# A change to a kernel

A Trainium2 kernel in raw Bass. Each change is traced through the code before it is run; then its result is given, and at the end why.

## The inputs

From the reference program:

~~~python
kernel_name = 'mk_sandwich_d1_jaxref_r4_d31c33'
~~~

The reference program's inputs, by name, type and shape:

~~~text
L0_attn_x: float32 [1, 2048, 1024]
L0_attn_Wq: float32 [1024, 1024]
L0_attn_Wkv: float32 [1024, 512]
L0_attn_Wo: float32 [1024, 1024]
L0_attn_bo: float32 [1024]
L0_ffn_gate_Wq: int32 [2752, 512]
L0_ffn_up_Wq: int32 [2752, 512]
L0_ffn_down_Wq: int32 [1024, 1376]
L0_ffn_gate_scale: float32 [2752, 16]
L0_ffn_gate_zero: float32 [2752, 16]
L0_ffn_up_scale: float32 [2752, 16]
L0_ffn_up_zero: float32 [2752, 16]
L0_ffn_down_scale: float32 [1024, 43]
L0_ffn_down_zero: float32 [1024, 43]
~~~

## The kernel

This version passes the check below. Parts that the changes do not touch are left out, as marked.

~~~python
from contextlib import ExitStack
import concourse.bass as bass
from concourse import mybir
P = 128
BANK = 512
F32, F16, BF16, I32 = mybir.dt.float32, mybir.dt.float16, mybir.dt.bfloat16, mybir.dt.int32
ALU = mybir.AluOpType
ACT = mybir.ActivationFunctionType
AX = mybir.AxisListType
# ... lines 10 to 15 stand in the diff
QS = 16.0
CS = 64.0
HS = 16.0
MS = QS * QS
MASKED = -1.0e30
LEAST = -3.0e38
def build_constants(nc, ident, identb, causal, ones, sem):
    zeroed, made = sem("consts_zeroed"), sem("consts_made")
    with nc.Block() as block:
        @block.gpsimd
        def _(pool):
# ... lines 27 to 36 left out
class RowNorm:
    def __init__(self, nc, ctx, sem, name, in_scale, out_scale):
        self.nc = nc
        self.keep, self.root_scale = in_scale ** -2, (in_scale / out_scale) ** 2
        sb = lambda n, s: ctx.enter_context(nc.sbuf_tensor(f"{name}_{n}", s, F32))
        self.stats, self.mv = sb("stats", [P, 2, 2, 6]), sb("mv", [P, 2, 2])
        self.var, self.root, self.rstd = sb("var", [P, 2]), sb("root", [P, 2]), sb("rstd", [P, 2])
        self.stats_done, self.stats_seen, self.aggr_done, self.var_done, self.root_done, self.rstd_done = (
            sem(f"{name}_{n}") for n in
            ("stats_done", "stats_seen", "aggr_done", "var_done", "root_done", "rstd_done"))
    def on_vector(self, dve, r, wait_source, source, target, done, halves=None):
        nc = self.nc
        for s in range(2):
            wait_source(s)
            rows = source(s)
            half = rows.shape[-1] // 2
            nc.vector.bn_stats(self.stats[:, s, 0, :], rows[:, 0:half])
            nc.vector.bn_stats(self.stats[:, s, 1, :], rows[:, half:]).then_inc(self.stats_done, 1)
# ... lines 55 to 74 left out
def project_qk(nc, x, wq, wkv, ident, x_hi, x_lo, w_hi, w_lo, wv_hi, wv_lo, qk_hi, qk_lo, sem):
    T, D = x.shape
    KC = D // P
    QK = qk_hi.shape[0]
    NB, TILES, COLS = T // BANK, BANK // P, QK // P
    VC = wv_hi.shape[2]
    RING = 5
    WBUF = 4
# ... lines 83 to 86 left out
    w_loaded = [sem(f"b_w_loaded{s}") for s in range(WBUF)]
    w_cut_hi, w_cut_lo = sem("b_w_cut_hi"), sem("b_w_cut_lo")
    norm_done, turned, x_cut_hi, x_cut_lo = (sem("b_" + n) for n in ("norm_done", "turned", "x_cut_hi", "x_cut_lo"))
    product, hi_done, lo_done = sem("b_product"), sem("b_hi_done"), sem("b_lo_done")
    hi_stored = [sem(f"b_hi_stored{b}") for b in range(RING)]
    lo_stored = [sem(f"b_lo_stored{b}") for b in range(RING)]
    out_scale = QS / (XS * WS)
    with ExitStack() as ctx:
        sb = lambda n, s, d=F32: ctx.enter_context(nc.sbuf_tensor("b_" + n, s, d))
# ... lines 96 to 118 left out
        def _(sp):
            def load_tile(b, s):
                sp.dma_start(X[:, s, :], x[bass.ds((TILES * b + s) * P, P), :]).then_inc(x_loaded[s], 16)
            def body(b, first, last):
# ... lines 123 to 126 left out
                for c in range(COLS):
                    r = c % RING
                    sp.wait_ge(hi_done, COLS * b + c + 1)
                    sp.dma_start(qk_hi[c * P:(c + 1) * P, bass.ds(b * BANK, BANK)], HI[:, r, :]
                                 ).then_inc(hi_stored[r], 16)
                    sp.wait_ge(lo_done, COLS * b + c + 1)
                    sp.dma_start(qk_lo[c * P:(c + 1) * P, bass.ds(b * BANK, BANK)], LO[:, r, :]
                                 ).then_inc(lo_stored[r], 16)
            for s in range(TILES):
                load_tile(0, s)
            for i in range(KC):
                if i >= WBUF:
                    sp.wait_ge(w_cut_lo, 3 * (i - WBUF) + 3)
                sp.dma_start(W[:, i % WBUF, 0:D], wq[i * P:(i + 1) * P, :]).then_inc(w_loaded[i % WBUF], 16)
                sp.dma_start(W[:, i % WBUF, D:], wkv[i * P:(i + 1) * P, :]).then_inc(w_loaded[i % WBUF], 16)
            all_blocks(sp, body)
            for r in range(RING):
                sp.wait_ge(hi_stored[r], 16 * 2 * NB)
                sp.wait_ge(lo_stored[r], 16 * 2 * NB)
        @block.tensor
        def _(pe):
# ... lines 148 to 157 left out
            def column_chunk(b, c, k):
                wh, wl = (w[:, k, c * P:(c + 1) * P] for w in (w_hi, w_lo))
# ... lines 160 to 164 left out
            def body(b, first, last):
                pe.wait_ge(x_cut_lo, TILES * b + TILES)
                if first:
                    for k in range(KC):
                        pe.wait_ge(w_cut_lo, 3 * k + 3)
                        for c in range(RING):
                            done = column_chunk(b, c, k)
                            if k == KC - 1:
                                done.then_inc(product, 1)
                for c in range(COLS):
                    if not (first and c < RING):
# ... lines 176 to 178 left out
                        done.then_inc(product, 1)
# ... lines 180 to 185 left out
        def _(act):
# ... lines 187 to 190 left out
            def body(b, first, last):
                for c in range(COLS):
                    if not (first and c < RING):
                        act.wait_ge(hi_stored[c % RING], 16 * (2 * b + c // RING))
                    act.wait_ge(product, COLS * b + c + 1)
# ... lines 196 to 206 left out
            for i in range(KC):
                act.wait_ge(w_loaded[i % WBUF], 32 * (i // WBUF) + 32)
                nc.scalar.activation(w_hi[:, i, 0:D], W[:, i % WBUF, 0:D], ACT.Copy, scale=WS).then_inc(w_cut_hi, 1)
# ... lines 210 to 214 left out
        def _(dve):
# ... lines 216 to 223 left out
            def body(b, first, last):
                for c in range(COLS):
                    if not (first and c < RING):
                        dve.wait_ge(lo_stored[c % RING], 16 * (2 * b + c // RING))
# ... lines 228 to 248 left out
def attend(nc, x_hi, x_lo, wv_hi, wv_lo, qk_hi, qk_lo, v_sb, ident, identb, causal, ones, c_hi, c_lo, sem):
    T = qk_hi.shape[1]
    D = c_hi.shape[1] * P
    HD = D // HEADS
    NT, NB, REP = T // P, T // BANK, HEADS // GROUPS
    TPB = BANK // P
    STACK = 3 * HD
    RING = 5
# ... lines 257 to 268 left out
    STEPS = len(steps)
# ... lines 270 to 280 left out
    assert sorted((t, u) for parts in visits for t, u, _, _ in parts) == [
        (t, u) for t in range(NT) for u in range(t // TPB + 1)]
# ... lines 283 to 292 left out
    for b in range(NB):
        first, last = first_of[b], last_of[b]
# ... lines 295 to 304 left out
    for n, (_, a, c, _, _) in enumerate(sums):
# ... lines 306 to 322 left out
    with ExitStack() as ctx:
        sb = lambda n, s, d=F32: ctx.enter_context(nc.sbuf_tensor("c_" + n, s, d))
# ... lines 325 to 336 left out
        def prob(g, s, lo, hi):
            slot = REP * ((STEPS * g + s) % RING)
            return PROB[:, slot:slot + REP, lo:hi]
        @block.sync
        def _(sp):
            def load_stack(g):
                buf = g % 2
                krows = slice(D + g * HD, D + (g + 1) * HD)
                for row, (qs, ks) in enumerate(((qk_hi, qk_hi), (qk_lo, qk_hi), (qk_hi, qk_lo))):
                    part = slice(row * HD, (row + 1) * HD)
                    for h in range(REP):
                        sp.dma_start(Q[part, buf, :, h, :],
                                     qs[g * P + h * HD:g * P + (h + 1) * HD, :].rearrange("d (b t) -> d b t", t=BANK)
                                     ).then_inc(stack_loaded[buf], 16)
                    sp.dma_start(K[part, buf], ks[krows, :]).then_inc(stack_loaded[buf], 16)
            def load_heads(g):
                buf = g % 2
                sp.dma_start(QH[:, buf, :], qk_hi[g * P:(g + 1) * P, :]).then_inc(heads_loaded[buf], 16)
                for h in range(REP):
                    sp.dma_start(KH[h * HD:(h + 1) * HD, buf, :], qk_hi[D + g * HD:D + (g + 1) * HD, :]
                                 ).then_inc(heads_loaded[buf], 16)
# ... lines 358 to 385 left out
        def _(pe):
            def visit(g, v):
                buf, parts = g % 2, visits[v]
                diagonal = [(t, u, w, at) for t, u, w, at in parts if u == t // TPB]
                def buffer_free(half):
                    if g or v:
                        pe.wait_ge(maxed, 2 * (VISITS * g + v) - 1 + half)
# ... lines 393 to 398 left out
                for half in range(2):
                    if not diagonal:
                        buffer_free(half)
                    for h in (2 * half, 2 * half + 1):
                        rows = slice(h * HD, (h + 1) * HD)
# ... lines 404 to 422 left out
            def scores(g, s, heads):
                b, parts = steps[s]
# ... lines 425 to 437 left out
            def products(g, s):
                b, parts = steps[s]
# ... lines 440 to 448 left out
            def sums_after(g, s):
                for n, (b, a, c, half, place) in enumerate(sums):
# ... lines 451 to 456 left out
                    else:
                        pe.wait_ge(added, 2 * (len(pairs) * g + pairs.index((a, c))) + half + 1)
# ... lines 459 to 464 left out
            def half_value_tile(i, half):
                if half == 0 and i >= 2:
                    pe.wait_ge(v_done, i - 1)
                KC = x_hi.shape[1]
# ... lines 469 to 524 left out
        def _(act):
# ... lines 526 to 553 left out
        def _(dve):
            def visit(g, v):
                for half in range(2):
                    heads = slice(2 * half, 2 * half + 2)
                    dve.wait_ge(unit_done, 2 * (VISITS * g + v) + half + 1)
# ... lines 559 to 585 left out
            def invert_piece(g, b, i):
# ... lines 587 to 590 left out
                else:
# ... lines 592 to 596 left out
                    nc.vector.transpose(R[:, :], RT[:].rearrange("p (c o) -> p c o", o=1)
                                        .broadcast_to([P, BANK // HD, HD])).then_inc(spread, 1)
# ... lines 599 to 621 left out
        def _(pool):
# ... lines 623 to 638 left out
            def add_pair(g, a, c):
                pool.wait_ge(pv_done, STEPS * g + a + 1)
                pool.wait_ge(exp_done, REP * (STEPS * g + c + 1))
                if len(steps[c][1]) == 1:
                    for half in range(2):
                        add(g, a, c, half * HALF, (half + 1) * HALF, 0).then_inc(added, 1)
# ... lines 645 to 661 left out
def project_context(nc, c_hi, c_lo, wo, bo, x, x1_dram, ident, x2_hi, x2_lo, sem):
    KC, T = c_hi.shape[1], c_hi.shape[2]
    D = KC * P
    PAIRS = T // P // 2
# ... lines 666 to 670 left out
    with ExitStack() as ctx:
        sb = lambda n, s, d=F32: ctx.enter_context(nc.sbuf_tensor("d_" + n, s, d))
# ... lines 673 to 677 left out
        YP = ctx.enter_context(nc.psum_tensor("d_yp", [P, 2, D], F32))
# ... lines 679 to 685 left out
        def _(sp):
# ... lines 687 to 689 left out
            def store_rows(i):
                for s in range(2):
                    sp.wait_ge(x1_done, 2 * i + s + 1)
                    sp.dma_start(x1_dram[tokens(i, s), :], X1[:, s, :]).then_inc(x1_stored[s], 16)
            for k in range(KC):
                sp.dma_start(raw[k], wo[k * P:(k + 1) * P, :]).then_inc(wo_loaded[k], 16)
            sp.dma_start(BO[:], bo.rearrange("(o n) -> o n", o=1).broadcast_to([P, D])).then_inc(bo_loaded, 16)
# ... lines 697 to 704 left out
        def _(pe):
# ... lines 706 to 712 left out
            def product(i, s):
# ... lines 714 to 739 left out
        def _(dve):
# ... lines 741 to 744 left out
            def cut_turned(i):
                for s in range(2):
                    dve.wait_ge(hi_done, 2 * i + s + 1)
                    nc.vector.tensor_tensor(x2_lo[:, :, tokens(i, s)], XT[:, s, :].rearrange("p (c t) -> p c t", t=P),
                                            x2_hi[:, :, tokens(i, s)], ALU.subtract).then_inc(lo_done, 1)
# ... lines 750 to 774 left out
        def _(act):
            def cut_turned(i):
                for s in range(2):
                    act.wait_ge(turned, 2 * i + s + 1)
                    nc.scalar.activation(x2_hi[:, :, tokens(i, s)], XT[:, s, :].rearrange("p (c t) -> p c t", t=P),
# ... lines 780 to 791 left out
        def _(pool):
            def residual(i, first):
                for s in range(2):
                    if not first:
                        pool.wait_ge(x1_stored[s], 16 * i)
                    pool.wait_ge(x_loaded[s], 16 * i + 16)
                    pool.wait_ge(y_normed, 2 * i + s + 1)
                    nc.gpsimd.tensor_tensor(X1[:, s, :], X[:, s, :], Y[:, s, :], ALU.add).then_inc(x1_done, 1)
# ... lines 800 to 806 stand in the diff
    inter = quantised[0][0].shape[1]
    FULL, REST = inter // P, inter % P
    RUN = QGROUP // 2
    JC = D // 2 // P
    assert FULL % 4 == 1 and REST == QGROUP and NB == 4 and D == 2 * BANK and JC == 4
    GATE, UP, DOWN = range(3)
# ... lines 813 to 815 left out
    pairs = [("gate", 0), ("up", 0), ("rest", FULL), ("gate", 2), ("up", 2)]
    pairs += [(kind, c) for c in range(4, FULL - 1, 2) for kind in ("gate", "up")] + [("both", FULL - 1)]
    PAIRS = len(pairs)
    units = [(q, p) for q in range(PAIRS) for p in range(NB // 2)]
    def role(q):
        return pairs[q][0]
    def tasks_of(q):
        role_, c = pairs[q]
# ... lines 824 to 830 stand in the diff
    def put(u, task):
        beside.setdefault(u, []).append(len(tasks))
        tasks.append(task)
    for u in units:
        q, p = u
# ... lines 836 to 839 left out
        for place in places:
            number = sum(1 for t in tasks if t[2] == DOWN)
            if number < len(downs):
                down_in.setdefault(u, []).append(number)
                put(u, (None, place, DOWN, number))
    assert sum(1 for t in tasks if t[2] == DOWN) == len(downs)
    unit_of = {k: u for u, ks in beside.items() for k in ks}
    down_task = [k for k, t in enumerate(tasks) if t[2] == DOWN]
    def fast(q):
        return q >= PLAIN
    def products(q):
        if role(q) == "rest":
            return ["1", "2"]
        if fast(q):
            return ["P1", "P6", "P7", "P5", "P2", "P4", "P3"]
        return ["12", "22", "11", "21"] if q == PLAIN - 1 else ["11", "12", "21", "22"]
    def tiles(q):
        return ["22", "11", "21", "12"] if fast(q) else products(q)
    def silus(q):
        return {"gate": tiles(q), "up": [], "both": ["11", "12"], "rest": tiles(q)}[role(q)]
    def hs(q):
        return {"gate": [], "up": tiles(q), "both": ["21", "22"], "rest": tiles(q)}[role(q)]
# ... lines 862 to 867 left out
    product_no, silu_no, h_no, join_no = (numbered(f) for f in (products, silus, hs, joins))
# ... lines 869 to 873 left out
    def last_reader(u, name):
        q, _ = u
# ... lines 876 to 882 left out
    def silu_of(q, name):
        if role(q) == "up":
            return q - 1, name
        return (q, {"21": "11", "22": "12"}[name]) if role(q) == "both" else (q, name)
    slot_user, silu_waits = {}, {}
    for u in units:
        q, p = u
        for name in silus(q):
            silu_waits[u + (name,)] = slot_user.get((p, silu_slot(name)))
        for name in hs(q):
            slot_user[p, silu_slot(silu_of(q, name)[1])] = h_no[u + (name,)]
    def output(q, name):
        if role(q) == "up":
            return pairs[q][1] + int(name[0]) - 1, int(name[1]) - 1
        return pairs[q][1], int(name[-1]) - 1
    def rows_of_words(task):
        _, _, kind, at = task
        if kind != DOWN or downs[at][0] < FULL // 2:
            return P, 2
        return (P, 1) if downs[at][0] == FULL // 2 else (REST, 1)
    def unpacks(task):
# ... lines 904 to 906 left out
        return [(slice(0, 3 * RUN), 0, False), (slice(3 * RUN, P), 0, True)] if n == P else [(slice(0, REST), 0, True)]
    def down_loads(number):
        m = downs[number][0]
        if m < FULL // 2:
            return [(0, P, m * P)]
        if m == FULL // 2:
            return [(0, 3 * RUN, m * P), (3 * RUN, RUN, m * P)]
# ... lines 914 to 920 stand in the diff
                   (3, 0): [(1, 0), (1, 1)], (3, 1): [(1, 2), (1, 3)]}
    T_MADE = 3 * 2 * JC
    raw_loaded = [sem(f"e_raw_loaded{s}") for s in range(2)]
    unpacked, shifted, scaled, summed = (sem(f"e_{n}") for n in ("unpacked", "shifted", "scaled", "summed"))
    cut_hi, cut_lo = sem("e_cut_hi"), sem("e_cut_lo")
    down_hi, down_lo, down_hi_stored, down_lo_stored = (
        sem(f"e_down_{n}") for n in ("hi", "lo", "hi_stored", "lo_stored"))
    product, copied, joined, silu_done = (sem(f"e_{n}") for n in ("product", "copied", "joined", "silu_done"))
    h_done, hi_done, lo_done = (sem(f"e_{n}") for n in ("h_done", "hi_done", "lo_done"))
    hi_stored, lo_stored = ([sem(f"e_{n}_stored{s}") for s in range(2)] for n in ("hi", "lo"))
    t_part, t_made, t3_part, t3_made, t_cut_hi, t_cut_lo = (
        sem(f"e_{n}") for n in ("t_part", "t_made", "t3_part", "t3_made", "t_cut_hi", "t_cut_lo"))
    counter = {"silu": silu_done, "h": h_done, "join": joined, "copy": copied}
    with ExitStack() as ctx:
        sb = lambda n, s, d=F32: ctx.enter_context(nc.sbuf_tensor("e_" + n, s, d))
        RAW, NIBBLES = sb("raw", [P, 2, BANK], I32), sb("nibbles", [P, 2, BANK], I32)
# ... lines 937 to 943 stand in the diff
        HH, HL = sb("hh", [P, 2, BANK], F16), sb("hl", [P, 2, BANK], F16)
        PS = ctx.enter_context(nc.psum_tensor("e_ps", [P, 8, BANK], F32))
        block = ctx.enter_context(nc.Block())
        P1, U2, U3 = (SUMS[:, i, :] for i in range(3))
        A11, A12, S3, A22, S1, S2, S4 = range(7)
        def cut_of(name, q, w):
            if name == "S":
                return w[:, q % 2, S1:S4 + 1, :], S[:]
            i = ("W1", "W2").index(name)
            return w[:, q % 2, 2 * i:2 * i + 2, :], W[:, i]
        def rows_of(x, p, half, block_of):
            tok = slice((2 * p + block_of) * BANK, (2 * p + block_of + 1) * BANK)
            return x[:, half * JC:(half + 1) * JC, tok]
# ... lines 957 to 963 stand in the diff
            return S[:, j % 2 * 2, :] if p else (U2, U3)[j % 2]
        def t_no(p, i, j):
            return 3 * (JC * p + j) + i if i < 4 else T_MADE + JC * p + j + 1
        def t_made_no(p, i, j):
            return 2 * (JC * p + j) + i if i < 3 else 2 * 2 * JC + JC * p + j + 1
        def height(q):
            return REST if role(q) == "rest" else P
        def bank(u, name):
            return PS[:, bank_of[u + (name,)], :]
        def summed_in(u, name):
# ... lines 974 to 976 left out
            return H[:, (h_no[u + (name,)] - 1) % 2, :]
        def tile_of(u, name):
            if not fast(u[0]):
                return bank(u, name), product, product_no[u + (name,)]
            return summed_in(u, name), joined, join_no[u + (name,)]
        @block.sync
        def _(sp):
            def load(k):
                slot = k % 2
                if k >= 2:
                    sp.wait_ge(scaled, k - 1)
                _, _, kind, at = tasks[k]
                if kind == DOWN:
                    words, scales, zeros = quantised[DOWN]
                    half = downs[at][1]
                    cols = slice(half * BANK, (half + 1) * BANK)
                    for first, n, row in down_loads(at):
                        g = row // RUN
# ... lines 995 to 1005 stand in the diff
                                 words.rearrange("(j p) i -> p j i", p=P)[:, :, at * P:(at + 1) * P]
                                 ).then_inc(raw_loaded[slot], 16)
                    for table, dst in ((zeros, ZEROS), (scales, SCALES)):
                        sp.dma_start(dst[:, slot, :], table[:, at * BANK:(at + 1) * BANK].unsqueeze(0)
                                     .broadcast_to([RUN, P // RUN, BANK])).then_inc(raw_loaded[slot], 16)
                else:
                    for of in (GATE, UP):
                        words, scales, zeros = quantised[of]
                        into = slice(of * REST, (of + 1) * REST)
                        sp.dma_start(RAW[:, slot, :].rearrange("p (j i) -> p j i", j=JC)[:, :, into],
                                     words.rearrange("(j p) i -> p j i", p=P)[:, :, at * P:]
                                     ).then_inc(raw_loaded[slot], 16)
                        for j in range(JC):
                            col = at * BANK + j * REST
                            for table, dst in ((zeros, ZEROS), (scales, SCALES)):
                                sp.dma_start(dst[:, slot, j * P + into.start:j * P + into.stop],
                                             table[:, col:col + REST].unsqueeze(0).broadcast_to([RUN, P // RUN, REST])
                                             ).then_inc(raw_loaded[slot], 16)
            def store_down(number):
                m, half = downs[number]
                n, planes = rows_of_words(tasks[down_task[number]])
                c = 2 * m if planes == 2 else FULL - 1 + m - FULL // 2
                cols = slice(half * BANK, (half + 1) * BANK)
                for buf, done, dram, stored in ((DH, down_hi, wd_hi, down_hi_stored), (DL, down_lo, wd_lo, down_lo_stored)):
                    sp.wait_ge(done, number + 1)
                    sp.dma_start(dram[c * P:c * P + n * planes, cols].rearrange("(c p) d -> p c d", c=planes),
                                 buf[0:n, 0:planes, :]).then_inc(stored, 16)
            for k in range(AT_START + 2):
                load(k)
            for u in units:
# ... lines 1036 to 1045 stand in the diff
                    at = slice((2 * p + half) * BANK, (2 * p + half + 1) * BANK)
                    sp.wait_ge(hi_done, i + 1)
# ... lines 1048 to 1058 stand in the diff
            def bank_free(u, name):
                at = bank_of[u + (name,)]
                if at in readers:
                    signal, value = readers[at]
                    pe.wait_ge(counter[signal], value)
                readers[at] = last_reader(u, name)
            def quarter(u, name, slot, rows, first, last):
                out, (xh, xl), s = bank(u, name), rows, u[0] % 2
                for j in range(JC):
                    wh, wl = (w[:, s, slot, j * P:(j + 1) * P] for w in (w_hi, w_lo))
                    nc.tensor.matmul(out, wh, xh[:, j, :], start=(first and j == 0), stop=False)
                    nc.tensor.matmul(out, wh, xl[:, j, :], start=False, stop=False)
                    done = nc.tensor.matmul(out, wl, xh[:, j, :], start=False, stop=(last and j == JC - 1))
                return done
            def plain(u):
                q, p = u
                for name in products(q):
                    bank_free(u, name)
                    row, col = (0, int(name) - 1) if len(name) == 1 else (int(name[0]) - 1, int(name[1]) - 1)
                    if row:
                        pe.wait_ge(cut_lo, cut_no[q, "W2"])
                    quarter(u, name, (A11, S3)[row], b_of(p, 0, col), True, False)
                    quarter(u, name, (A12, A22)[row], b_of(p, 1, col), False, True).then_inc(product, 1)
            def strassen(u):
                q, p = u
                steps = (("P1", None, A11, b_of(p, 0, 0)), ("P6", "S", S2, t_of(p, 2)), ("P7", "W2", S3, t_of(p, 3)),
                         ("P5", None, S1, t_of(p, 1)), ("P2", None, A12, b_of(p, 1, 0)), ("P4", None, A22, t_of(p, 4)),
                         ("P3", None, S4, b_of(p, 1, 1)))
                for name, weights, slot, rows in steps:
                    bank_free(u, name)
                    if weights:
                        pe.wait_ge(cut_lo, cut_no[q, weights])
                    if q == PLAIN and name == "P6":
                        pe.wait_ge(t_cut_lo, t_no(p, 3, JC - 1))
                    if q == PLAIN and name == "P4":
                        pe.wait_ge(t_cut_lo, t_no(p, 4, JC - 1))
                    quarter(u, name, slot, rows, True, True).then_inc(product, 1)
# ... lines 1096 to 1099 left out
        def _(dve):
            def unpack(k):
# ... lines 1102 to 1105 left out
                dve.wait_ge(raw_loaded[slot], loaded_by(k))
# ... lines 1107 to 1123 left out
            def cut_down(number):
                n, planes = rows_of_words(tasks[down_task[number]])
                i = tasks[down_task[number]][1]
                dve.wait_ge(down_hi, number + 1)
                if number:
                    dve.wait_ge(down_lo_stored, 16 * number)
                nc.vector.scalar_tensor_tensor(DL[0:n, 0:planes, :], W[0:n, i, 0:planes, :], WS, DH[0:n, 0:planes, :],
                                               ALU.mult, ALU.subtract).then_inc(down_lo, 1)
            def cut(q, name):
                dve.wait_ge(cut_hi, cut_no[q, name])
                (lo, of), (hi, _) = cut_of(name, q, w_lo), cut_of(name, q, w_hi)
                nc.vector.scalar_tensor_tensor(lo, of, GS, hi, ALU.mult, ALU.subtract).then_inc(cut_lo, 1)
            def make_t1_t2(p, j):
# ... lines 1137 to 1139 left out
                parts = 3 * (JC * p + j)
# ... lines 1141 to 1144 left out
                dve.wait_ge(t_part, parts + 2)
# ... lines 1146 to 1148 left out
                dve.wait_ge(t_part, parts + 3)
# ... lines 1150 to 1160 left out
            def make_t4(p, j):
                (b21, l21), (c2, d2) = ((hi[:, j, :], lo[:, j, :]) for hi, lo in (b_of(p, 1, 0), t_of(p, 2)))
                t4, other = t_sum(p, 4, j), S[:, 1, :] if p else P1
                parts = 3 * 2 * JC + 2 * (JC * p + j)
                dve.wait_ge(t_cut_lo, t_no(p, 4, j) - 2 if j >= 2 else t_no(0, 4, JC - 1) if p else T_MADE)
# ... lines 1166 to 1171 left out
                dve.wait_ge(t_part, parts + 2)
# ... lines 1173 to 1177 left out
            def gated(u, name):
# ... lines 1179 to 1182 left out
                of, signal, value = tile_of(u, name)
# ... lines 1184 to 1187 left out
                dve.wait_ge(signal, value)
                up = of[n:2 * n, :] if role(q) == "rest" else of
                nc.vector.scalar_tensor_tensor(H[0:n, i % 2, :], up, HS * in_scale, SILU[0:n, p, silu_slot(gate_name), :],
                                               ALU.mult, ALU.mult).then_inc(h_done, 1)
            def join(u, name):
                q, p = u
                no = join_no[u + (name,)]
                of, with_, out = {"U2": ("P6", P1, U2), "U3": ("P7", U2, U3), "22": ("P5", U3, None),
# ... lines 1196 to 1202 left out
                if name in ("U2", "U3") and u == (PLAIN, 0):
                    dve.wait_ge(t_cut_lo, t_no(0, 4, JC - 1))
                if out is None:
# ... lines 1206 to 1208 left out
                    if key in h_no and h_no[key] > 2:
                        dve.wait_ge(lo_done, h_no[key] - 2)
                dve.wait_ge(product, product_no[u + (of,)])
                nc.vector.tensor_tensor(out, bank(u, of), with_, ALU.add).then_inc(joined, 1)
# ... lines 1213 to 1294 left out
        def _(act):
            def cut(q, name):
                hi, of = cut_of(name, q, w_hi)
# ... lines 1298 to 1301 left out
                else:
                    act.wait_ge(scaled, task_no[q, ("W1", "W2").index(name)] + 1)
                nc.scalar.activation(hi, of, ACT.Copy, scale=GS).then_inc(cut_hi, 1)
            def cut_down(number):
# ... lines 1306 to 1308 left out
                if number:
                    act.wait_ge(down_hi_stored, 16 * number)
                    act.wait_ge(down_lo, number)
                nc.scalar.activation(DH[0:n, 0:planes, :], W[0:n, tasks[k][1], 0:planes, :], ACT.Copy, scale=WS
                                     ).then_inc(down_hi, 1)
            def cut_t(p, i, j):
                hi, _ = t_of(p, i)
                if i == 3:
                    act.wait_ge(t3_made, JC * p + j + 1)
                else:
                    act.wait_ge(t_made, t_made_no(p, i, j))
                if i == 4:
                    act.wait_ge(product, product_no[PLAIN - 1, p, "22"])
                nc.scalar.activation(hi[:, j, :], t_sum(p, i, j), ACT.Copy).then_inc(t_cut_hi, 1)
            def silu(u, name):
# ... lines 1324 to 1326 left out
                of, signal, value = tile_of(u, name)
# ... lines 1328 to 1330 left out
                act.wait_ge(signal, value)
                nc.scalar.activation(SILU[0:n, p, silu_slot(name), :], of[0:n, :], ACT.Silu, scale=in_scale
                                     ).then_inc(silu_done, 1)
            def lead(u, name):
                q, _ = u
# ... lines 1336 to 1338 left out
                if i >= 2:
                    act.wait_ge(hi_stored[i % 2], 16 * (i // 2))
# ... lines 1341 to 1378 left out
            def strassen(u):
# ... lines 1380 to 1382 left out
                act.wait_ge(t_cut_lo, t_no(0, 4, JC - 1))
                act.wait_ge(product, product_no[u + ("P1",)])
# ... lines 1385 to 1417 left out
        def _(pool):
# ... lines 1419 to 1424 left out
            def sums(q):
# ... lines 1426 to 1430 left out
                if q == PLAIN + 1:
                    pool.wait_ge(t_cut_lo, t_no(1, 4, JC - 1))
# ... lines 1433 to 1440 left out
            def trail(u, name):
                q, _ = u
                n, i = height(q), h_no[u + (name,)] - 1
                if i >= 2:
                    pool.wait_ge(lo_stored[i % 2], 16 * (i // 2))
# ... lines 1446 to 1450 left out
            for u in units:
                q, p = u
                for k in beside.get(u, []):
                    scale(k)
                if p and q + 1 < PAIRS and fast(q + 1):
# ... lines 1456 to 1462 stand in the diff
    CHUNKS = FULL + 1
# ... lines 1464 to 1470 stand in the diff
    stored = [sem(f"f_stored{u}") for u in range(2)]
# ... lines 1472 to 1478 stand in the diff
        norm = RowNorm(nc, ctx, sem, "f_norm", HS * WS, 1.0)
        YP = ctx.enter_context(nc.psum_tensor("f_yp", [P, 2, 2, D], F32))
# ... lines 1481 to 1486 stand in the diff
                for buf, src in ((H_HI, h_hi), (H_LO, h_lo)):
                    sp.dma_start(buf[:, u, 0:FULL, :], src[0:FULL * P, rows(i, u)].rearrange("(c p) t -> p c t", p=P)
                                 ).then_inc(h_loaded[u], 16)
                    sp.dma_start(buf[0:REST, u, FULL, :], src[FULL * P:, rows(i, u)]).then_inc(h_loaded[u], 16)
            def load_x(i, u):
                sp.dma_start(X[:, u], x1_dram[rows(i, u), :].rearrange("(s p) d -> p s d", p=P)
                             ).then_inc(x_loaded[u], 16)
# ... lines 1494 to 1503 stand in the diff
                                         ).then_inc(part_loaded[i], 16)
            for u in range(2):
                load_x(0, u)
            with sp.Fori(0, ROUNDS - 1) as i:
                for u in range(2):
                    sp.wait_ge(product, 4 * i + 2 * u + 2)
                    load_h(i + 1, u)
                    store(i, u)
                    load_x(i + 1, u)
            for u in range(2):
                store(ROUNDS - 1, u)
            for u in range(2):
# ... lines 1516 to 1531 stand in the diff
                for c in range(APART):
# ... lines 1533 to 1545 stand in the diff
                for u in range(2):
                    pe.wait_ge(h_loaded[u], 64 * i)
# ... lines 1548 to 1554 stand in the diff
            def normalise(i, u, first):
                if not first:
                    dve.wait_ge(stored[u], 16 * i)
                norm.on_vector(dve, 2 * i + u, lambda s: dve.wait_ge(product, 4 * i + 2 * u + s + 1),
                               lambda s: YP[:, u, s, :], lambda s: Z[:, u, s, :], normed)
            normalise(0, 0, True)
            normalise(0, 1, True)
            with dve.Fori(1, ROUNDS) as i:
                for u in range(2):
# ... lines 1564 to 1583 stand in the diff
                for u in range(2):
                    pool.wait_ge(x_loaded[u], 16 * i + 16)
                    for s in range(2):
                        pool.wait_ge(normed, 4 * i + 2 * u + s + 1)
                        nc.gpsimd.tensor_tensor(Z[:, u, s, :], X[:, u, s, :], Z[:, u, s, :], ALU.add
                                                ).then_inc(added, 1)
def sandwich_layer(nc, x, wq, wkv, wo, bo, gate_q, up_q, down_q, gate_s, gate_z, up_s, up_z,
                   down_s, down_z, out):
    T, D = x.shape
    NT, KC = T // P, D // P
    VC = wkv.shape[1] // 2
    QK = D + VC
    inter = gate_q.shape[1]
    qk_hi, qk_lo = (nc.dram_tensor(n, (QK, T), F16).ap() for n in ("qk_hi", "qk_lo"))
    h_hi, h_lo = (nc.dram_tensor(n, (inter, T), F16).ap() for n in ("h_hi", "h_lo"))
    wd_hi, wd_lo = (nc.dram_tensor(n, (inter, D), F16).ap() for n in ("wd_hi", "wd_lo"))
    x1_dram = nc.dram_tensor("x1_dram", (T, D), F32).ap()
    with ExitStack() as whole:
        def sem(name):
            return whole.enter_context(nc.semaphore(name))
        def tensor(stack, name, shape, dtype, side="left"):
            return stack.enter_context(nc.sbuf_tensor(name, shape, dtype, side=side))
        ident, identb = tensor(whole, "ident", [P, P], F32), tensor(whole, "identb", [P, P], BF16)
        causal, ones = tensor(whole, "causal", [P, P], BF16), tensor(whole, "ones", [P, D // HEADS], F32)
        build_constants(nc, ident, identb, causal, ones, sem)
        with ExitStack() as context:
            c_hi, c_lo = (tensor(context, n, [P, KC, T], F16) for n in ("c_hi", "c_lo"))
            with ExitStack() as attention:
                v_sb = tensor(attention, "v_sb", [P, NT, VC], F32, "right")
                wv_hi, wv_lo = (tensor(attention, n, [P, KC, VC], F16, "right") for n in ("wv_hi", "wv_lo"))
                with ExitStack() as stage:
                    w_hi, w_lo = (tensor(stage, n, [P, KC, QK], F16) for n in ("w_hi", "w_lo"))
                    project_qk(nc, x, wq, wkv, ident, c_hi, c_lo, w_hi, w_lo, wv_hi, wv_lo, qk_hi, qk_lo, sem)
                attend(nc, c_hi, c_lo, wv_hi, wv_lo, qk_hi, qk_lo, v_sb, ident, identb, causal, ones, c_hi, c_lo, sem)
# ... lines 1618 to 1627 stand in the diff
def by_turns(rows):
    full = rows // P * P
    return [at + r * (P // RUNS) + q for at in range(0, full, P) for q in range(P // RUNS) for r in range(RUNS)] + list(
        range(full, rows))
def even_then_odd(rows):
    words = by_turns(rows // 2)
    return [2 * w + odd for at in range(0, rows // 2, P) for odd in range(2) for w in words[at:at + P]]
def by_run(table):
    inter = table.shape[1]
    runs = table.reshape(-1, RUNS, inter)
    return [runs[:, :, at:at + P].transpose(1, 0, 2).reshape(RUNS, -1) for at in range(0, inter, P)]
# ... lines 1639 to 1659 left out
        args.append(nc.dram_tensor(name, a.shape, mybir.dt.from_np(a.dtype), kind="ExternalInput").ap())
# ... lines 1661 to 1664 left out
~~~

## The check

Each version is built for the chip and then run in the instruction-level simulator with its race detector on. The run must end, and the outputs must be finite and agree with the reference within bounds. A version can fail by a data race, a semaphore race, a deadlock, NaN or inf, wrong values, a read of memory that it has not written, or a refusal by the build. The simulator fills memory that was never written with NaN and refuses most reads of bytes that still belong to an earlier tile.

## Change 1, to the kernel above

~~~diff
--- before.py
+++ after.py
@@ -10,6 +10,7 @@
 EPS = 1e-5
 HEADS, GROUPS = 32, 8
 QGROUP = 64
+FIRST = 4
 RUNS = 4
 XS = 16.0
 WS = 1024.0
@@ -800,7 +801,7 @@
             residual(0, True)
             with pool.Fori(1, PAIRS) as i:
                 residual(i, False)
-def gate_and_up(nc, x2_hi, x2_lo, quantised, wd_hi, wd_lo, h_hi, h_lo, sem):
+def gate_and_up(nc, x2_hi, x2_lo, quantised, wd_hi, wd_lo, h_hi, h_lo, first, sem):
     KC, T = x2_hi.shape[1], x2_hi.shape[2]
     D = KC * P
     NB = T // BANK
@@ -824,7 +825,7 @@
         if role_ == "both":
             return [(GATE, c), (UP, c)]
         return [(None, c)] if role_ == "rest" else [(("gate", "up").index(role_), c + i) for i in range(2)]
-    downs = [(m, half) for m in range(FULL // 2 + 2) for half in range(2)]
+    downs = [(m, half) for m in (FULL // 2, FULL // 2 + 1, *range(FULL // 2)) for half in range(2)]
     tasks = [(0, i) + task for i, task in enumerate(tasks_of(0))]
     AT_START = len(tasks)
     beside, task_no, down_in = {}, {(0, i): i for i in range(AT_START)}, {}
@@ -914,7 +915,9 @@
         return [(0, REST, FULL // 2 * P + RUN)]
     def copies(task):
         _, _, kind, at = task
-        return 3 * len(down_loads(at)) if kind == DOWN else 3 if kind is not None else 2 * (1 + 2 * JC)
+        if kind == DOWN and downs[at][0] >= FULL // 2:
+            return sum(1 + 2 * n // RUN for _, n, _ in down_loads(at))
+        return 3 if kind is not None else 2 * (1 + 2 * JC)
     def loaded_by(k):
         return 16 * sum(copies(tasks[i]) for i in range(k % 2, k + 1, 2))
     made_beside = {(0, 0): [(0, 0)], (0, 1): [(0, 1)], (1, 0): [(0, 2)], (1, 1): [(0, 3)], (2, 0): [], (2, 1): [],
@@ -937,7 +940,8 @@
         ZEROS, SCALES = sb("zeros", [P, 2, BANK]), sb("scales", [P, 2, BANK])
         W, S = sb("w", [P, 2, 2, BANK]), sb("s", [P, 3, BANK])
         w_hi, w_lo = (sb(n, [P, 2, 7, BANK], F16) for n in ("w_hi", "w_lo"))
-        t_hi, t_lo = (sb(n, [P, 2, 3, JC, BANK], F16) for n in ("t_hi", "t_lo"))
+        t_hi, t_lo = (sb(n, [P, 3, JC, BANK], F16) for n in ("t_hi", "t_lo"))
+        t0_hi, t0_lo = (first.tiles[i][:].rearrange("p (t j i) -> p t j i", t=3, j=JC) for i in range(2))
         SUMS = sb("sums", [P, 3, BANK])
         DH, DL = sb("dh", [P, 2, BANK], F16), sb("dl", [P, 2, BANK], F16)
         SILU, H = sb("silu", [P, 2, 4, BANK]), sb("h", [P, 2, BANK])
@@ -957,7 +961,9 @@
         def b_of(p, half, block_of):
             return rows_of(x2_hi, p, half, block_of), rows_of(x2_lo, p, half, block_of)
         def t_of(p, i):
-            return b_of(p, 0, 1) if i == 4 else (t_hi[:, p, i - 1], t_lo[:, p, i - 1])
+            if i == 4:
+                return b_of(p, 0, 1)
+            return (t_hi[:, i - 1], t_lo[:, i - 1]) if p else (t0_hi[:, i - 1], t0_lo[:, i - 1])
         def t_sum(p, i, j):
             if i < 4:
                 return (U2, U3, S[:, 0, :])[i - 1]
@@ -995,11 +1001,14 @@
                         sp.dma_start(RAW[first:first + n, slot, :], words[row:row + n, cols]
                                      ).then_inc(raw_loaded[slot], 16)
                         for table, dst in ((zeros, ZEROS), (scales, SCALES)):
-                            runs = table[g:g + n // RUN, cols]
-                            sp.dma_start(dst[first:first + n, slot, :],
-                                         runs.unsqueeze(0).broadcast_to([RUN, P // RUN, BANK]) if row + P <= FULL // 2 * P
-                                         else runs.unsqueeze(1).broadcast_to([n // RUN, RUN, BANK])
-                                         ).then_inc(raw_loaded[slot], 16)
+                            if downs[at][0] < FULL // 2:
+                                sp.dma_start(dst[:, slot, :], table[g:g + P // RUN, cols].unsqueeze(0)
+                                             .broadcast_to([RUN, P // RUN, BANK])).then_inc(raw_loaded[slot], 16)
+                            else:
+                                for r in range(n // RUN):
+                                    sp.dma_start(dst[first + r * RUN:first + (r + 1) * RUN, slot, :],
+                                                 table[g + r:g + r + 1, cols].broadcast_to([RUN, BANK])
+                                                 ).then_inc(raw_loaded[slot], 16)
                 elif kind is not None:
                     words, scales, zeros = quantised[kind]
                     sp.dma_start(RAW[:, slot, :].rearrange("p (j i) -> p j i", j=JC),
@@ -1036,10 +1045,29 @@
                 for k in beside.get(u, []):
                     if k + 2 < len(tasks):
                         load(k + 2)
-                for number in down_in.get(u, []):
-                    store_down(number)
                 q, p = u
+                if u == units[-1]:
+                    sp.wait_ge(product, product_no[units[-2] + ("P5",)])
+                    ready_by = 1 + max(downs.index((m, 1)) for m in range(FIRST // 2))
+                    sp.wait_ge(down_hi_stored, 16 * ready_by)
+                    sp.wait_ge(down_lo_stored, 16 * ready_by)
+                    done_by = max(n for (of, _, name), n in h_no.items() if output(of, name)[0] < FIRST)
+                    for s in range(2):
+                        sp.wait_ge(hi_stored[s], 16 * ((done_by + 1 - s) // 2))
+                        sp.wait_ge(lo_stored[s], 16 * ((done_by + 1 - s) // 2))
+                    for i, (w, h) in enumerate(((wd_hi, h_hi), (wd_lo, h_lo))):
+                        sp.dma_start(first.weights(i), w[0:FIRST * P, :].rearrange("(c p) d -> p c d", p=P)
+                                     ).then_inc(first.loaded, 16)
+                        for of in range(2):
+                            sp.dma_start(first.rows(i, of), h[0:FIRST * P, of * 2 * P:(of + 1) * 2 * P]
+                                         .rearrange("(c p) t -> p c t", p=P)).then_inc(first.loaded, 16)
+                if role(q) != "up":
+                    for number in down_in.get(u, []):
+                        store_down(number)
                 for name in hs(q):
+                    if role(q) == "up" and name == hs(q)[2]:
+                        for number in down_in.get(u, []):
+                            store_down(number)
                     i = h_no[u + (name,)] - 1
                     c, half = output(q, name)
                     n = height(q)
@@ -1048,11 +1076,6 @@
                     sp.dma_start(h_hi[c * P:c * P + n, at], HH[0:n, i % 2, :]).then_inc(hi_stored[i % 2], 16)
                     sp.wait_ge(lo_done, i + 1)
                     sp.dma_start(h_lo[c * P:c * P + n, at], HL[0:n, i % 2, :]).then_inc(lo_stored[i % 2], 16)
-            sp.wait_ge(down_hi_stored, 16 * len(downs))
-            sp.wait_ge(down_lo_stored, 16 * len(downs))
-            for s in range(2):
-                sp.wait_ge(hi_stored[s], 16 * (len(h_no) // 2))
-                sp.wait_ge(lo_stored[s], 16 * (len(h_no) // 2))
         @block.tensor
         def _(pe):
             readers = {}
@@ -1456,7 +1479,17 @@
                     sums(q + 1)
                 for name in hs(q):
                     trail(u, name)
-def project_down(nc, h_hi, h_lo, w_hi, w_lo, x1_dram, out, sem):
+    return ([(of[s], 16 * (len(h_no) // 2)) for of in (hi_stored, lo_stored) for s in range(2)]
+            + [(of, 16 * len(downs)) for of in (down_hi_stored, down_lo_stored)])
+class First:
+    def __init__(self, tiles, loaded):
+        self.tiles, self.loaded = tiles, loaded
+    def weights(self, i):
+        return self.tiles[i][:, 0:FIRST * 2 * BANK].rearrange("p (c d) -> p c d", c=FIRST)
+    def rows(self, i, of):
+        at = FIRST * 2 * BANK + of * FIRST * 2 * P
+        return self.tiles[i][:, at:at + FIRST * 2 * P].rearrange("p (c t) -> p c t", c=FIRST)
+def project_down(nc, h_hi, h_lo, w_hi, w_lo, first, stored_before, x1_dram, out, sem):
     D = w_hi.shape[1]
     inter, T = h_hi.shape
     FULL, REST = inter // P, inter % P
@@ -1464,7 +1497,7 @@
     BLOCK = 2 * P
     ROUNDS = T // BLOCK // 2
     APART = 16
-    parts = [(0, 1), (1, 3), (3, 6), (6, 10), (10, APART), (APART, FULL)]
+    parts = [(FIRST, 8), (8, 12), (12, APART), (APART, FULL)]
     w_loaded, part_loaded = ([sem(f"f_{n}_loaded{i}") for i in range(len(parts))] for n in ("w", "part"))
     h_loaded = [sem(f"f_h_loaded{u}") for u in range(2)]
     x_loaded = [sem(f"f_x_loaded{u}") for u in range(2)]
@@ -1472,7 +1505,7 @@
     product, normed, added, cleared = sem("f_product"), sem("f_normed"), sem("f_added"), sem("f_cleared")
     with ExitStack() as ctx:
         sb = lambda n, s, d=F32: ctx.enter_context(nc.sbuf_tensor("f_" + n, s, d))
-        wd_hi, wd_lo = (sb(n, [P, CHUNKS, D], F16) for n in ("wd_hi", "wd_lo"))
+        wd_hi, wd_lo = (sb(n, [P, CHUNKS - FIRST, D], F16) for n in ("wd_hi", "wd_lo"))
         H_HI, H_LO = (sb(n, [P, 2, CHUNKS, BLOCK], F16) for n in ("h_hi", "h_lo"))
         X = sb("x", [P, 2, 2, D])
         Z = sb("z", [P, 2, 2, D])
@@ -1481,6 +1514,8 @@
         block = ctx.enter_context(nc.Block())
         def rows(i, u):
             return bass.ds((2 * i + u) * BLOCK, BLOCK)
+        def weights(i, c):
+            return first.weights(i)[:, c] if c < FIRST else (wd_hi, wd_lo)[i][:, c - FIRST]
         @block.sync
         def _(sp):
             def load_h(i, u):
@@ -1494,10 +1529,12 @@
             def store(i, u):
                 sp.wait_ge(added, 4 * i + 2 * u + 2)
                 sp.dma_start(out[rows(i, u), :].rearrange("(s p) d -> p s d", p=P), Z[:, u]).then_inc(stored[u], 16)
-            for i, (first, end) in enumerate(parts):
+            for signal, value in stored_before:
+                sp.wait_ge(signal, value)
+            for i, (start, end) in enumerate(parts):
                 for u in range(2):
                     for buf, src in ((H_HI, h_hi), (H_LO, h_lo)):
-                        sp.dma_start(buf[:, u, first:end, :], src[first * P:end * P, rows(0, u)]
+                        sp.dma_start(buf[:, u, start:end, :], src[start * P:end * P, rows(0, u)]
                                      .rearrange("(c p) t -> p c t", p=P)).then_inc(part_loaded[i], 16)
                         if end == FULL:
                             sp.dma_start(buf[0:REST, u, FULL, :], src[FULL * P:, rows(0, u)]
@@ -1516,16 +1553,22 @@
                 sp.wait_ge(stored[u], 16 * ROUNDS)
         @block.tensor
         def _(pe):
-            def part_product(u, s, c):
-                hh, hl = (h[:, u, c, s * P:(s + 1) * P] for h in (H_HI, H_LO))
-                for stat, w, a, z in ((hh, wd_hi, 1, 0), (hh, wd_lo, 0, 0), (hl, wd_hi, 0, 1)):
+            def part_product(u, s, c, opening):
+                if opening and c < FIRST:
+                    hh, hl = (first.rows(i, u)[:, c, s * P:(s + 1) * P] for i in range(2))
+                else:
+                    hh, hl = (h[:, u, c, s * P:(s + 1) * P] for h in (H_HI, H_LO))
+                wh, wl = (weights(i, c) for i in range(2))
+                for stat, w, a, z in ((hh, wh, 1, 0), (hh, wl, 0, 0), (hl, wh, 0, 1)):
                     for n in range(0, D, BANK):
-                        last = nc.tensor.matmul(YP[:, u, s, n:n + BANK], stat, w[:, c, n:n + BANK],
+                        last = nc.tensor.matmul(YP[:, u, s, n:n + BANK], stat, w[:, n:n + BANK],
                                                 start=(c == 0 and a == 1), stop=(c == CHUNKS - 1 and z == 1))
                 return last
             def arrived(c):
-                for i, (first, end) in enumerate(parts):
-                    if c == first:
+                if c == 0:
+                    pe.wait_ge(first.loaded, 16 * 6)
+                for i, (start, end) in enumerate(parts):
+                    if c == start:
                         pe.wait_ge(w_loaded[i], 16 * (4 if end == FULL else 2))
                         pe.wait_ge(part_loaded[i], 16 * (8 if end == FULL else 4))
             def first_round():
@@ -1533,13 +1576,13 @@
                     arrived(c)
                     for u in range(2):
                         for s in range(2):
-                            part_product(u, s, c)
+                            part_product(u, s, c, True)
                 arrived(APART)
                 pe.wait_ge(cleared, 1)
                 for u in range(2):
                     for s in range(2):
                         for c in range(APART, CHUNKS):
-                            last = part_product(u, s, c)
+                            last = part_product(u, s, c, True)
                         last.then_inc(product, 1)
             first_round()
             with pe.Fori(1, ROUNDS) as i:
@@ -1548,7 +1591,7 @@
                     for s in range(2):
                         pe.wait_ge(normed, 4 * i + 2 * u + s - 3)
                         for c in range(CHUNKS):
-                            last = part_product(u, s, c)
+                            last = part_product(u, s, c, False)
                         last.then_inc(product, 1)
         @block.vector
         def _(dve):
@@ -1564,20 +1607,24 @@
                     normalise(i, u, False)
         @block.scalar
         def _(act):
-            for i, (first, end) in enumerate(parts):
+            for signal, value in stored_before:
+                act.wait_ge(signal, value)
+            for i, (start, end) in enumerate(parts):
                 for buf, src in ((wd_hi, w_hi), (wd_lo, w_lo)):
-                    act.dma_start(buf[:, first:end, :], src[first * P:end * P, :].rearrange("(c p) d -> p c d", p=P)
-                                  ).then_inc(w_loaded[i], 16)
+                    act.dma_start(buf[:, start - FIRST:end - FIRST, :],
+                                  src[start * P:end * P, :].rearrange("(c p) d -> p c d", p=P)).then_inc(w_loaded[i], 16)
                     if end == FULL:
-                        act.dma_start(buf[0:REST, FULL, :], src[FULL * P:, :]).then_inc(w_loaded[i], 16)
+                        act.dma_start(buf[0:REST, FULL - FIRST, :], src[FULL * P:, :]).then_inc(w_loaded[i], 16)
             with act.Fori(0, 2 * ROUNDS) as r:
                 norm.on_scalar(act, r)
         @block.gpsimd
         def _(pool):
+            for signal, value in stored_before:
+                pool.wait_ge(signal, value)
             for h in (H_HI, H_LO):
                 nc.gpsimd.memset(h[REST:P, :, FULL, :], 0.0)
             for w in (wd_hi, wd_lo):
-                last = nc.gpsimd.memset(w[REST:P, FULL, :], 0.0)
+                last = nc.gpsimd.memset(w[REST:P, FULL - FIRST, :], 0.0)
             last.then_inc(cleared, 1)
             pool.wait_ge(cleared, 1)
             with pool.Fori(0, ROUNDS) as i:
@@ -1618,10 +1665,12 @@
             ffn = whole.enter_context(ExitStack())
             x2_hi, x2_lo = (tensor(ffn, n, [P, KC, T], F16, "right") for n in ("x2_hi", "x2_lo"))
             project_context(nc, c_hi, c_lo, wo, bo, x, x1_dram, ident, x2_hi, x2_lo, sem)
-        gate_and_up(nc, x2_hi, x2_lo, ((gate_q, gate_s, gate_z), (up_q, up_s, up_z), (down_q, down_s, down_z)),
-                    wd_hi, wd_lo, h_hi, h_lo, sem)
+        first = First([tensor(whole, n, [P, FIRST * (2 * BANK + 4 * P)], F16) for n in ("first_hi", "first_lo")],
+                      sem("first_loaded"))
+        stored = gate_and_up(nc, x2_hi, x2_lo, ((gate_q, gate_s, gate_z), (up_q, up_s, up_z), (down_q, down_s, down_z)),
+                             wd_hi, wd_lo, h_hi, h_lo, first, sem)
         ffn.close()
-        project_down(nc, h_hi, h_lo, wd_hi, wd_lo, x1_dram, out, sem)
+        project_down(nc, h_hi, h_lo, wd_hi, wd_lo, first, stored, x1_dram, out, sem)
 INPUTS = ["L0_attn_x", "L0_attn_Wq", "L0_attn_Wkv", "L0_attn_Wo", "L0_attn_bo", "L0_ffn_gate_Wq", "L0_ffn_up_Wq",
           "L0_ffn_down_Wq", "L0_ffn_gate_scale", "L0_ffn_gate_zero", "L0_ffn_up_scale", "L0_ffn_up_zero",
           "L0_ffn_down_scale", "L0_ffn_down_zero"]
~~~

### Trace

1. The diff, in order.
 - `FIRST = 4`.
 - `gate_and_up` gains `first`.
 - `downs` starts with the tail words (m = FULL//2, FULL//2+1).
 - `copies` gets a new count for tail tasks.
 - `t_hi, t_lo` lose their p axis; p=0 moves to `t0_hi, t0_lo`, views of `first.tiles`. `t_of` follows.
 - Scale and zero loads of the tail become one DMA per run (ZEROS, SCALES, `raw_loaded`).
 - In the last unit SP loads `first` (six DMAs). In "up" units the down stores move behind the second h tile.
 - Four final waits leave SP and are returned as a list.
 - Class `First` is added; `project_down` gets new `parts`, `wd_hi/wd_lo` of CHUNKS-FIRST chunks, `weights`, `part_product(..., opening)`, `arrived`, and waits on SP, ACT and Pool.
 - The caller allocates two tiles and `first_loaded`.

2. Sizes. The assert gives NB=4 and D=1024, so T=2048 and KC=8. FULL%4==1 and the old `(10, APART), (APART, FULL)` fit FULL=21 (inter 2752); that value is used below. FULL//2=10, CHUNKS=22 and PAIRS=5+16+1=22, so the last units are (21,0) and (21,1).

3. Tail loads. m=10 gives (0,96,1280) and (96,32,1280); m=11 gives (0,64,1312). DMAs issued: m=10 has 1+2·3 plus 1+2·1 = 10, m=11 has 1+2·2 = 5. `1 + 2 * n // RUN` gives 7+3 and 5. Other down tasks issue 3 and count 3. Is the content the same? The old form gave row g+r to partitions first+32r..+31, and so does `table[g + r:g + r + 1, cols].broadcast_to([RUN, BANK])`. The highest row is 42, in a table of 43 groups. A DMA source may repeat elements. This closes.

4. New order. Numbers 0..3 are m=10, 11; number 4+2m+half is m<10. `store_down`, `rows_of_words` and `down_loads` all go through `downs[number]`, so each block still lands at its own row `c`: 20, 21 or 2m. FIRST=4 needs m=0,1; `ready_by` = 1 + index of (1,1) = 8. Can later stores supply part of the 128? ACT's `cut_down` waits `down_hi_stored, 16 * number` before it makes the DH that store `number` reads, and DVE's waits `down_lo_stored, 16 * number`. One store per counter is therefore in flight, and 128 means numbers 0..7 have landed.

5. h rows 0..511 come from up0 (numbers 1..8) and up2. Rest takes 9..12, so up2 takes 13..20. `done_by`=20; for s=0, (21)//2=10, and for s=1, (20)//2=10. Slot 0 holds i=0,2,..18, ten stores; slot 1 also ten. `act.wait_ge(hi_stored[i % 2], 16 * (i // 2))` keeps one store per slot in flight, and `lo_stored` has the same in `trail`. The DRAM reads follow landed writes.

6. Aliasing. A tile has 4·(1024+512)=6144 elements; 3·JC·BANK = 6144, so the view divides exactly. Weights take 0..4095, rows `of` 4096+1024·of up to 6143. Who still reads t0 when SP overwrites it? The p=0 steps use `t_of` in P6, P7 and P5; P5 is the last, since P4 uses `t_of(p, 4)`, which is x2. The wait is on `product_no[units[-2] + ("P5",)]` with units[-2]=(21,0), the last p=0 unit. The Trainium skill's TensorE page says matmuls complete in program order, so P6 and P7 are also done. Unit (21,1) reads `t_hi[:, i - 1]`, the other tensor.
 The t0 writers, and `make_t4`'s read of `t_of(p, 2)`, precede `t_cut_lo` values that PE awaited at q==PLAIN (`t_no(p, 4, JC - 1)`). The overwrite is ordered after all of them.

7. Can the new SP wait block the chain? Before it SP has issued every store of units up to (21,0), and the loads beside (21,1) stand before it too. PE in (21,0) needs only those. Numbers 0..7 are the first eight of 24 downs. No cycle appears.

8. Up units. SP now stores h1, h2, then the downs, then h3, h4. With one down per unit, `cut_down(number)` waits only on a store of an earlier unit, already issued. The down store needs `down_hi`; the old SP order needed it before any h store of this unit, and the third lead needs the first h store, so the passing ACT stream must cut before its third lead. In the new order h1 and h2 leave earlier still, which delays nothing there. If two downs shared one up unit, the second cut would wait for a store behind h1 and h2, and would have to follow leads 1 and 2. The lines of `places` and the ACT body are left out, so this point cannot be decided; it is a residual risk.

9. Late waits. The block now ends with stores from HH, HL, DH, DL possibly in flight, and their SBUF is reallocated. First writers in `project_down`: SP loads, ACT loads and Pool memsets, each after `for signal, value in stored_before`. DVE writes stats and Z only after `product`, which follows PE's `w_loaded` and so ACT's waits. PE's first matmuls write PSUM only and read `first`, a separate tile on `whole`. Semaphores also live on `whole`. The returned values equal the removed ones: 16·24 and 16·(len(h_no)//2). DRAM reads of h by SP and wd by ACT follow the same list. Closed.

10. `first.loaded`: 2·(1+2)=6 DMAs, and PE waits 16·6 at c=0. `for first, n, row in down_loads(at)` is local to `load`, `quarter`'s `first` is a parameter, and the loops in `project_down` now use `start`. The object is not shadowed in printed lines that use it.

11. `project_down` round 0: c=0..3 use `first.rows(i, u)[:, c, ...]` for u=0,1, columns 0..511 = `rows(0, u)`. c=4..15 use parts 0..2, each waiting 32 and 64. c=16 opens part 3: `w_loaded` has 4 DMAs, `part_loaded` 8. Middle round i=1: H chunks 0..3 come from `load_h(i + 1, u)`, which loads 0:FULL with 4 DMAs, and PE waits 64·i. Last round i=3 waits 192 = three loads. Weights c=21 is local index 17 of 18; `FULL - FIRST`=17 gets its lower half by DMA and its upper half by memset before `cleared`. Slices 0:4, 4:8, 8:12, 12:17 cover the rest. `start=` still falls on c==0.

12. Space in `gate_and_up`, bytes per partition: x2 65536, constants 1152, first 24576, raw/nibbles/zeros/scales 16384, W+S 14336, w 28672, t 24576, SUMS 6144, DH/DL 4096, SILU+H 20480, HH/HL 4096: 210048. The usable size is about 212992, and the total equals the old one, since t fell from 49152 to 24576. In `project_down`, 73728+45056+32768+24576+1152 = 177280 plus small tensors. It fits.

13. Weighing. Counts, aliasing and reuse of freed SBUF close. The riskiest new access is the DMA into `first.tiles` over t0, closed by `sp.wait_ge(product, product_no[units[-2] + ("P5",)])`. What remains is the store order in up units, where a hang would need two downs in one such unit. The forecast is that the version passes.

Verdict before the run: it passes the check (chance of passing: 83 in 100).

### Result

The version passed the check.

## Why change 1 passed

A near version failed with a data race:

~~~text
RaceCondition: Single-core race (core 0)
WRITE(f_h_lo) without proper synchronization with prior op READ(e_hl) that updates e_lo_stored1 to 704, but this WRITE only waited on e_lo_stored1 >= 688. The prior op is SDMA packets on HWDGE queue of SP (qSPDynamicHW) engines 0,1,2,3,4,5,6,7,8,9,10,11,12,13,14,15 (#808 on engine 0).
Prior Instruction I-18288 :  SP DMACopy wait:S[e_lo_done]>=88 out=[dt.float16@h_lo_set+5244416:[[2048, 128], [1, 512]]] in=[dt.float16@e_hl_set+512:[[1024, 128], [1, 512]]] queue=qSPDynamicHW mode=Copy oob_is_err=True cce_op=AluOpType.bypass single_packet=False ant_dge_precooked=True  update:S[e_lo_stored1]+=16
[cut]
~~~

From that version to this one (the hunks that bear on the fault; 3 others are left out):

~~~diff
--- before.py
+++ after.py
@@ -1480,6 +1480,6 @@
                 for name in hs(q):
                     trail(u, name)
-    return ([(of[s], 16 * (len(h_no) // 2)) for of in (hi_stored, lo_stored) for s in range(2)],
-            [(of, 16 * len(downs)) for of in (down_hi_stored, down_lo_stored)])
+    return ([(of[s], 16 * (len(h_no) // 2)) for of in (hi_stored, lo_stored) for s in range(2)]
+            + [(of, 16 * len(downs)) for of in (down_hi_stored, down_lo_stored)])
 class First:
     def __init__(self, tiles, loaded):
@@ -1530,5 +1530,5 @@
                 sp.wait_ge(added, 4 * i + 2 * u + 2)
                 sp.dma_start(out[rows(i, u), :].rearrange("(s p) d -> p s d", p=P), Z[:, u]).then_inc(stored[u], 16)
-            for signal, value in h_stored:
+            for signal, value in stored_before:
                 sp.wait_ge(signal, value)
             for i, (start, end) in enumerate(parts):
@@ -1620,4 +1620,6 @@
         @block.gpsimd
         def _(pool):
+            for signal, value in stored_before:
+                pool.wait_ge(signal, value)
             for h in (H_HI, H_LO):
                 nc.gpsimd.memset(h[REST:P, :, FULL, :], 0.0)
~~~

The easiest place to break is the reuse of SBUF. SP's four closing waits left `gate_and_up`, so its last stores may still be reading HH, HL, DH and DL when `project_down` writes the same bytes under new names. The rule comes from the message and the Trainium skill's DMA page: only the full completion count shows that a DMA is done with its bytes.

The near version returned the h counts and the down counts as two lists; its SP waited for the h list (`h_stored`), and its Pool waited for neither. What its ACT waited for is not printed. Its message names a write of `f_h_lo` that waited only for `e_lo_stored1 >= 688`, against a store reading `e_hl` that raises it to 704.

The printed code fixes the writer. `h_no` has 80 + 4 + 4 = 88 entries, so SP's list asks for 16·44 = 704. Pool's last `trail`, i = 87, waits `16 * (i // 2)` = 688. The writer is therefore Pool's `nc.gpsimd.memset(h[REST:P, :, FULL, :], 0.0)`.

This version puts `for signal, value in stored_before: pool.wait_ge(signal, value)` before that memset and gives SP and ACT the whole list too. The counts 704 and 16·24 = 384 cover every store. In the kernel before the change, SP's waits at the block's end protected the memset.

On a chip. No chip run of this version is shown, and a pass in the simulator leaves that open.

The trace in hindsight. The forecast was right. Step 9 decided it: it listed SP loads, ACT loads and Pool memsets as first writers and closed each with `stored_before`. Step 9 did leave PSUM thin: "PE's first matmuls write PSUM only" does not order `f_yp`, which at 16 KiB per partition fills all eight banks, after the last readers of `e_ps`. The order there must come from the end of the block, whose workings are not printed; the pass settles it for the simulator only. Step 8 rested on the left-out `places` lines and ACT body; the pass shows that the new store order ends. Step 2's FULL = 21 was inferred. The message agrees: element 5244416 is row 2560 = 20·128, column 1536, the last full h chunk.

To carry over. When the completion waits of a block's last DMAs are moved into the next block, check every engine that first writes the freed SBUF there, memsets included, for a wait to the full count on every store that reads it.
